# A change to a kernel

A Trainium2 kernel in raw Bass for eight cores. Each change is traced through the code before it is run; then its result is given, and at the end why.

## The inputs

From the reference program:

~~~python
kernel_name = 'mk_seq_postln_d1_jaxref_2048_572356'
def setup_inputs(seed: int = 0):
    np.random.seed(seed)
    _w = jnp.asarray
    def _L0_attn_setup():
        import jax, jax.numpy as jnp
        import numpy as np
        D_MODEL = 2048
        NHEAD = 16
        LN_EPS = 1e-05
        key = jax.random.key(seed)
        ks = jax.random.split(key, 6)
        scale = 1.0 / np.sqrt(D_MODEL)
        return {'x': jax.random.normal(ks[0], (4, 4096, D_MODEL), dtype=jnp.float32), 'Wq': jax.random.normal(ks[1], (D_MODEL, D_MODEL), dtype=jnp.float32) * scale, 'Wv': jax.random.normal(ks[2], (D_MODEL, D_MODEL), dtype=jnp.float32) * scale, 'Wg': jax.random.normal(ks[3], (D_MODEL, D_MODEL), dtype=jnp.float32) * scale, 'Wo': jax.random.normal(ks[4], (D_MODEL, D_MODEL), dtype=jnp.float32) * scale, 'beta': jnp.full((NHEAD,), -0.2, dtype=jnp.float32), 'ln_g': jnp.ones((D_MODEL,), dtype=jnp.float32), 'ln_b': jnp.zeros((D_MODEL,), dtype=jnp.float32)}
    _L0_attn_in = _L0_attn_setup()
    def _L0_ffn_setup():
        import jax, jax.numpy as jnp
        import numpy as np
        HIDDEN = 2048
        INTER = 8192
        BATCH, LOCAL_SEQ = (2, 4096)
        key = jax.random.key(seed)
        k1, k2, k3 = jax.random.split(key, 3)
        h_shard = jax.random.normal(k1, (BATCH, LOCAL_SEQ, HIDDEN), dtype=jnp.float32)
        w_gate_up = jax.random.normal(k2, (2 * INTER, HIDDEN), dtype=jnp.float32) * 0.02
        w_down = jax.random.normal(k3, (HIDDEN, INTER), dtype=jnp.float32) * 0.02
        return {'h_shard': h_shard, 'w_gate_up': w_gate_up, 'w_down': w_down}
    _L0_ffn_in = _L0_ffn_setup()
    _d = {
        "L0_attn_x": _L0_attn_in["x"],
        "L0_attn_Wq": _L0_attn_in["Wq"],
        "L0_attn_Wv": _L0_attn_in["Wv"],
        "L0_attn_Wg": _L0_attn_in["Wg"],
        "L0_attn_Wo": _L0_attn_in["Wo"],
        "L0_attn_beta": _L0_attn_in["beta"],
        "L0_attn_ln_g": _L0_attn_in["ln_g"],
        "L0_attn_ln_b": _L0_attn_in["ln_b"],
        "L0_ffn_w_gate_up": _L0_ffn_in["w_gate_up"],
        "L0_ffn_w_down": _L0_ffn_in["w_down"],
    }
    _x0 = _d["L0_attn_x"]
    _d["L0_attn_x"] = jax.random.normal(jax.random.fold_in(jax.random.key(seed), 1), (4, 2048, 2048), dtype=_x0.dtype)
    del _x0
    return _d
~~~

## The kernel

This version passes the check below. Parts that the changes do not touch are left out, as marked.

~~~python
import contextlib
import numpy as np
import concourse.bass as bass
import concourse.mybir as mybir
from concourse.bass_utils import run_bass_kernel_spmd
F32 = mybir.dt.float32
BF16 = mybir.dt.bfloat16
AF = mybir.ActivationFunctionType
ALU = mybir.AluOpType
AX = mybir.AxisListType
AP = bass.AP
D = 2048
TOK = 1024
INTER = 8192
H = 16
KT = D // 128
NCH = TOK // 128
NT = 512
NPAIR = INTER // 128
WP = 8
NW = NPAIR // WP
EPS = 1e-5
NWARM = 14
NPAN = 3 * KT - 12
RING = 8
GURING = 3
NPL = 2
WRING = 5
KB = 1024
BLOCKS = [(0, 2), (2, 7), (7, 16)]
SIDE0 = [[], [(2, 3), (3, 5), (5, 7)], [(7, 9), (9, 11), (11, 13), (13, 15), (15, 16)]]
PANELS = [4, 2, 1]
def sum_count(b, side, g):
    return g // 2 + 1 + 4 * side if b == 0 else 12 + 24 * (b - 1) + 8 * side + g + 1
def bank_of(g):
    return g % 6
def panel_slot(i):
    return i % RING
def panel_count(i):
    return i // RING + 1
def unit_of(u):
    return u % NPL, u // NPL
def prods(j):
    return 7 * (j - NPL + 1)
def wd_count(m):
    return 32 * (m // 8) + 8 * (m % 8 // 2) + 8
def wd_home(m):
    return (m % WRING, m // WRING + 1) if m < 8 * NW - 3 else (WRING + m - (8 * NW - 3), 1)
def last_bank(i):
    return (5 + i) % 8
def last_pieces(ci):
    whole = [(n * 512, 512, n) for n in range(4)]
    return whole if ci < NCH - 1 else whole[:3] + [(1536, 256, 3), (1792, 256, 3)]
ROW_CUTS = (0, 640, 1216, D)
def build_program():
    nc = bass.Bass("TRN2", target_bir_lowering=False)
    dram = lambda n, sh: nc.dram_tensor(n, sh, F32, kind="ExternalInput").ap()
# ... lines 58 to 64 left out
    wo = dram("wo", [128, KT * D])
    wgu = dram("wgu", [NPAIR * 128, 2 * KT * 128])
    wd = dram("wd", [NW * 4 * 128, WP * 512])
    beta16 = dram("beta16", [1, H])
    lng_col = dram("lng_col", [128, KT])
    lnb_col = dram("lnb_col", [128, KT])
    ln1_row = nc.dram_tensor("ln1_row", [2, TOK], F32).ap()
    out_loc = nc.dram_tensor("out_loc", [TOK, D], F32, kind="ExternalOutput").ap()
    es = contextlib.ExitStack()
    sem = lambda n: es.enter_context(nc.semaphore(n))
    small = lambda n, sh, dt: es.enter_context(nc.sbuf_tensor(n, sh, dt))
    arena = small("arena", [128, 192 * KB // 4], F32)
    base = nc.sbuf_base - 192 * KB
    RA, RB, RC, RD = base, base + 32 * KB, base + 64 * KB, base + 128 * KB
    at = lambda n, sh, dt, off: nc.alloc_sbuf_tensor_at(n, sh, dt, offset=off)
    act = at("act", [128, NCH * D], BF16, RA)
    x_f = at("x_f", [128, 2 * TOK], F32, RA)
    w_f = at("w_f", [128, 2 * 512], F32, RA + 8 * KB)
    xT = at("xT", [128, KT * TOK], BF16, RB)
    gu = at("gu", [128, GURING * 2 * D], BF16, RB)
    t1 = at("t1", [128, 2 * D], BF16, RB + 24 * KB)
    wo_s = at("wo_s", [128, KT * D], BF16, RC)
    xcar = at("xcar", [128, NCH * D], BF16, RC + 32 * KB)
    nsum = at("nsum", [128, 2 * 3072], BF16, RC)
    hbuf = at("hbuf", [128, WP * TOK], BF16, RC + 12 * KB)
    wd_s = at("wd_s", [128, WRING * 4 * 512], BF16, RC + 28 * KB)
    t6 = at("t6", [128, 2 * D], BF16, RC + 48 * KB)
    t7 = at("t7", [128, 2 * D], BF16, RC + 56 * KB)
    ring = at("ring", [128, RING * KT * 128], BF16, RD)
    part = [at("part01", [128, 16 * NT], F32, RD + 32 * KB), at("part2", [128, 8 * NT], F32, RC)]
    ring2 = at("ring2", [128, KT * 512], BF16, RC + 16 * KB)
    gate = at("gate", [128, 8 * TOK], BF16, RD + 32 * KB)
    st = at("st", [128, TOK], F32, RD + 48 * KB)
    sq = at("sq", [128, TOK], F32, RD + 52 * KB)
    s1 = at("s1", [128, TOK], F32, RD + 56 * KB)
    s2 = at("s2", [128, TOK], F32, RD + 60 * KB)
    acc = at("acc", [128, NCH * D], F32, RD)
    atmp = small("atmp", [128, 2 * TOK], F32)
    abase = nc.sbuf_base - 8 * KB
    xb = at("xb", [128, 2 * D], BF16, abase)
    xsq = at("xsq", [128, 256], F32, abase)
    sil = small("sil", [128, 2 * NT], F32)
    tmp = at("tmp", [128, 6 * NT], F32, abase)
    warm = at("warm", [128, NT], BF16, nc.sbuf_base - 4 * KB)
    wr = at("wr", [128, 128], F32, nc.sbuf_base - 4 * KB)
    sbase = nc.sbuf_base - 4 * KB
    red = at("red", [128, 64], F32, sbase)
    gat = at("gat", [32, 4 * 64], F32, sbase + 256)
    tot = at("tot", [32, 64], F32, sbase + 1280)
    lnm = at("lnm", [32, 64], F32, sbase + 1536)
    lnv = at("lnv", [32, 64], F32, sbase + 1792)
    lns = at("lns", [32, 64], F32, sbase + 2048)
    lnt = at("lnt", [32, 64], F32, sbase + 2304)
    junk = at("junk", [128, 2 * NT], F32, nc.sbuf_base - 4 * KB)
    lng = small("lng", [128, KT], F32)
    lnb = small("lnb", [128, KT], F32)
    lam = small("lam", [128, H], F32)
    ll = small("ll", [128, H], F32)
    cfl = small("cfl", [128, 1], F32)
    rcol = small("rcol", [128, NCH], F32)
    wred = small("wred", [128, NCH * H], BF16)
    x0s = small("x0s", [128, KT], BF16)
    ecol = small("ecol", [128, H * KT], BF16)
    epsc = small("epsc", [128, 1], F32)
    bns = small("bns", [128, 2 * 24], F32)
    mv = small("mv", [128, 2 * 2], F32)
    rn = small("rn", [128, 2 * 2], F32)
    fs = small("fs", [128, 2 * 16], F32)
    fm = small("fm", [128, 2 * 2], F32)
    fv = small("fv", [128, 2], F32)
    fe = small("fe", [128, 2], F32)
    fr = small("fr", [128, 2 * 2], F32)
    P = [es.enter_context(nc.psum_tensor(f"p{i}", [128, 512], F32)) for i in range(8)]
    def act_k(k, n2=None):
        if n2 is None:
            return AP(act, k * 128, [[NCH * D, 128], [D, NCH], [1, 128]])
        return AP(act, n2 * 4 * D + k * 128, [[NCH * D, 128], [D, 4], [1, 128]])
    def as_chunks(t, width, off, n):
        return AP(t, off, [[width, 128], [128, n], [1, 128]])
    d_small = sem("d_small")
    d_h = [sem(f"d_h{k}") for k in range(2)]
    d_st = [[sem(f"d_st{b}_{i}") for i in range(len(p))] for b, p in enumerate(SIDE0)]
    d_ws = [[[sem(f"d_w{b}_{e}_{i}") for i in range(4 // PANELS[b])] for e in (1, 2)] for b in range(3)]
    d_ring = [sem(f"d_ring{i}") for i in range(RING)]
    d_car, d_wo = sem("d_car"), sem("d_wo")
    d_gat, d_lnw, d_lnb = sem("d_gat"), sem("d_lnw"), sem("d_lnb")
    d_xr = [sem(f"d_xr{i}") for i in range(NCH)]
    d_tr = [sem(f"d_tr{i}") for i in range(NCH)]
    d_gu = [sem(f"d_gu{i}") for i in range(GURING)]
    d_wd = [sem(f"d_wd{i}") for i in range(WRING + 3)]
    d_out = sem("d_out")
    s_st, s_grp, s_z, s_wo = sem("s_st"), sem("s_grp"), sem("s_z"), sem("s_wo")
    s_gate, s_up, s_dn, s_prod = sem("s_gate"), sem("s_up"), sem("s_dn"), sem("s_prod")
    s_k, s_ts, s_ws = sem("s_k"), sem("s_ts"), sem("s_ws")
    s_d45, s_c21, s_d12, s_c12 = sem("s_d45"), sem("s_c21"), sem("s_d12"), sem("s_c12")
    s_c11, s_c22 = sem("s_c11"), sem("s_c22")
    s_iota, s_fsc = sem("s_iota"), sem("s_fsc")
    s_castw, s_pact, s_table = sem("s_castw"), sem("s_pact"), sem("s_table")
    s_lam, s_ll, s_wexp, s_qev, s_col = sem("s_lam"), sem("s_ll"), sem("s_wexp"), sem("s_qev"), sem("s_col")
    s_sq, s_std, s_aff, s_gsil = sem("s_sq"), sem("s_std"), sem("s_aff"), sem("s_gsil")
    s_std2, s_xb, s_fsil = sem("s_std2"), sem("s_xb"), sem("s_fsil")
    s_fsq, s_fstd, s_on2 = sem("s_fsq"), sem("s_fstd"), sem("s_on2")
    s_warm, s_castx, s_pdve = sem("s_warm"), sem("s_cast"), sem("s_pdve")
    s_x0, s_wmul, s_wred, s_e, s_scan = sem("s_x0"), sem("s_wmul"), sem("s_wred"), sem("s_e"), sem("s_scan")
    s_y, s_s1, s_s2, s_msq, s_var = sem("s_y"), sem("s_s1"), sem("s_s2"), sem("s_msq"), sem("s_var")
    s_trn, s_red, s_tot, s_mean = sem("s_trn"), sem("s_red"), sem("s_tot"), sem("s_mean")
    s_rstd, s_ln1, s_ar, s_a, s_y2 = sem("s_rstd"), sem("s_ln1"), sem("s_ar"), sem("s_a"), sem("s_y2")
    s_lnt = sem("s_lnt")
    s_wev, s_bn, s_mv, s_rs2, s_nm2 = sem("s_wev"), sem("s_bn"), sem("s_mv"), sem("s_rs2"), sem("s_nm2")
    s_accn, s_fh, s_dacc = sem("s_accn"), sem("s_fh"), sem("s_dacc")
    s_fsum, s_fmean, s_fvar, s_fsq5 = sem("s_fsum"), sem("s_fmean"), sem("s_fvar"), sem("s_fsq5")
    s_frs, s_fnm, s_on1 = sem("s_frs"), sem("s_fnm"), sem("s_on1")
    def part_of(side, g):
        t = part[side // 2]
        return t, (8 if side == 2 else 16) * NT, (8 * (side % 2) + g) * NT
    def temp(q, i):
        o = (3 * (q % 2) + i) * NT
        return tmp[:, o:o + NT]
    def half_tok(t, off, row, n):
        return AP(t, off, [[NCH * D if t is act else 2 * D, 128], [row, 4], [1, n]])
    def raw(j, block):
        o = (j % GURING) * 2 * D + block * 1024
        return gu[:, o:o + 1024]
    def wsum(j, i):
        o = (j % 2) * 3072 + i * 1024
        return nsum[:, o:o + 1024]
    def h_at(j, n2):
        o = (j % WP) * TOK + n2 * NT
        return hbuf[:, o:o + NT]
    blk = es.enter_context(nc.Block())
    @blk.sync
    def _(sy):
        for k in range(2):
            sy.dma_start(x_f[:, k * TOK:(k + 1) * TOK], x_t[:, k * TOK:(k + 1) * TOK]).then_inc(d_h[k], 16)
        sy.wait_ge(s_st, 64)
        sy.dma_start(lam[:, :], AP(beta16.tensor, 0, [[0, 128], [1, H]])).then_inc(d_small, 16)
        sy.dma_start(cfl[:, :], AP(cflag.tensor, 0, [[0, 128], [1, 1]])).then_inc(d_small, 16)
        sy.dma_start(lng[:, :], lng_col).then_inc(d_small, 16)
        sy.dma_start(lnb[:, :], lnb_col).then_inc(d_small, 16)
        sy.wait_ge(s_red, 2)
        for e in range(2):
            sy.dma_start(gat[:, e * 64:(e + 1) * 64], red[32 * e:32 * e + 32, :]).then_inc(d_gat, 16)
        sy.wait_ge(s_lnt, 1)
        sy.dma_start(AP(ln1_row.tensor, 0, [[32, 32], [TOK, 2], [1, 32]]),
                     AP(lnt, 0, [[64, 32], [32, 2], [1, 32]])).then_inc(d_lnw, 16)
        sy.wait_ge(d_lnw, 16)
        for t1, e in ((s2, 1), (s1, 0)):
            sy.dma_start(t1[:, :], AP(ln1_row.tensor, e * TOK, [[0, 128], [1, TOK]])).then_inc(d_lnb, 16)
        for ci in (2, 3, 0, 1, 4, 5, 6, 7):
            if ci < 4:
                sy.wait_ge(s_grp, {2: 60, 3: 64, 0: 68, 1: 72}[ci])
            elif ci == 4:
                sy.wait_ge(s_y2, 12)
            elif ci == 5:
                sy.wait_ge(s_y2, 16)
            sy.dma_start(acc[:, ci * D:(ci + 1) * D],
                         x_loc[ci * 128:(ci + 1) * 128, :]).then_inc(d_xr[ci], 16)
        for c in range(NCH):
            sy.wait_ge(s_wo, 4 * (c + 1))
            sy.wait_ge(s_xb, c + 1)
            sy.dma_start_transpose(AP(act, c * D, [[NCH * D, 128], [128, KT], [1, 128]]),
                                   xb[:, (c % 2) * D:(c % 2 + 1) * D]).then_inc(d_tr[c], 16)
        for ci in range(NCH):
            for e in range(2):
                sy.wait_ge(s_on1, 2 * ci + e + 1)
                sy.dma_start(out_loc[ci * 128:(ci + 1) * 128, ROW_CUTS[e]:ROW_CUTS[e + 1]],
                             acc[:, ci * D + ROW_CUTS[e]:ci * D + ROW_CUTS[e + 1]]).then_inc(d_out, 16)
        sy.wait_ge(d_out, 16 * 3 * NCH)
    @blk.gpsimd
    def _(g):
        def startup(b, i):
            k0, k1 = SIDE0[b][i]
            g.dma_start(xT[:, k0 * TOK:k1 * TOK], x_t[:, k0 * TOK:k1 * TOK]).then_inc(d_st[b][i], 16)
            g.dma_start(ring[:, k0 * 512:k1 * 512], wq0[:, k0 * 512:k1 * 512]).then_inc(d_st[b][i], 16)
        def other_side(b, side, i):
            k0, k1 = BLOCKS[b]
            n = PANELS[b] * (k1 - k0) * 128
            o = k0 * 512 + i * n
            dst = ring[:, KT * 512 + o:KT * 512 + o + n] if side == 1 else ring2[:, o:o + n]
            src = wq12[:, (side - 1) * KT * 512 + o:(side - 1) * KT * 512 + o + n]
            g.dma_start(dst, src).then_inc(d_ws[b][side - 1][i], 16)
        def panel(i):
            s = panel_slot(i)
            if i >= 8:
                g.wait_ge(s_grp, 2 * (i - 8) + 2)
            else:
                g.wait_ge(s_st, 56 if i < 4 else 64)
            g.dma_start(ring[:, s * D:(s + 1) * D],
                        wpan[i * 128:(i + 1) * 128, :]).then_inc(d_ring[s], 16)
        def carry(c):
            g.dma_start(xcar[:, c * D:(c + 1) * D],
                        x_car[c * 128:(c + 1) * 128, :]).then_inc(d_car, 16)
        for b in range(3):
            for i in range(len(SIDE0[b])):
                startup(b, i)
            for side in (1, 2):
                for i in range(4 // PANELS[b]):
                    other_side(b, side, i)
            if b == 0:
                g.iota(rcol[:, :], [[-128, NCH]], base=TOK - 1, channel_multiplier=-1,
                       allow_small_or_imprecise_dtypes=True)
                g.memset(epsc[:, :], EPS).then_inc(s_iota, 1)
        g.memset(fs[:, :], 0.0).then_inc(s_fsc, 1)
        g.wait_ge(s_fsc, 1)
        for m in range(2):
            g.memset(fs[:, m * 16 + 15:m * 16 + 16], EPS * D * D).then_inc(s_fsc, 1)
        for i in range(4):
            panel(i)
        for c in range(NCH):
            carry(c)
        panel(4)
        for i in range(5, NPAN):
            panel(i)
            if i % 2 == 1:
                k = (i - 5) // 2
                if k == 0:
                    g.wait_ge(s_pdve, sum_count(2, 2, 7))
                if k == 8:
                    g.wait_ge(s_z, 2)
                g.dma_start(wo_s[:, k * D:(k + 1) * D], wo[:, k * D:(k + 1) * D]).then_inc(d_wo, 16)
        g.wait_ge(s_grp, 72)
        def pair(j):
            if GURING <= j < GURING + NPL:
                g.wait_ge(s_up, NPL + j - GURING + 1)
            elif j >= GURING + NPL:
                g.wait_ge(s_prod, prods(j - GURING))
            g.dma_start(gu[:, (j % GURING) * 2 * D:(j % GURING + 1) * 2 * D],
                        wgu[j * 128:(j + 1) * 128, :]).then_inc(d_gu[j % GURING], 16)
        def down_piece(m):
            slot = wd_home(m)[0]
            if slot < WRING:
                if m >= WRING:
                    g.wait_ge(s_dn, wd_count(m - WRING))
                dst = wd_s[:, slot * 2048:(slot + 1) * 2048]
            else:
                i = slot - WRING
                g.wait_ge(s_prod, prods(NPAIR - 3 + i // 2))
                o = ((NPAIR - 3 + i // 2) % GURING) * 2 * D + (i % 2) * 2048
                dst = gu[:, o:o + 2048]
            r = m // 2
            g.dma_start(dst, wd[r * 128:(r + 1) * 128, (m % 2) * 2048:(m % 2 + 1) * 2048]
                        ).then_inc(d_wd[slot], 16)
        for j in range(GURING):
            pair(j)
        g.wait_ge(s_wo, 32)
        for m in range(WRING):
            down_piece(m)
        for w in range(NW):
            for jj in range(WP):
                j = w * WP + jj + GURING
                if j < NPAIR:
                    pair(j)
            for m in range(8 * w + WRING, 8 * w + WRING + 8):
                if m < 8 * NW - 3:
                    down_piece(m)
        for m in range(8 * NW - 3, 8 * NW):
            down_piece(m)
    @blk.tensor
    def _(t):
        t.wait_ge(s_warm, 1)
        for _ in range(NWARM):
            t.matmul(P[7][:, :], warm[:, 0:128], warm[:, :], start=True, stop=True)
        def startup_mm(b, side, g, k):
            p, n2 = g // 2, g % 2
            k0, k1 = BLOCKS[b]
            if side == 0:
                w = ring[:, k * 512 + p * 128:k * 512 + (p + 1) * 128]
            else:
                o = k0 * 512 + (p * (k1 - k0) + k - k0) * 128
                w = ring[:, KT * 512 + o:KT * 512 + o + 128] if side == 1 else ring2[:, o:o + 128]
            return t.matmul(P[g][:, :], w, xT[:, k * TOK + n2 * NT:k * TOK + (n2 + 1) * NT],
                            start=(k == k0), stop=(k == k1 - 1))
        def startup_bank(b, side, g):
            if side == 0 and b == 0:
                return
            b0, side0 = (b, side - 1) if side else (b - 1, 2)
            if b0 == 0 and g % 2:
                t.wait_ge(s_pact, g // 2 + 1 + 4 * side0)
            else:
                t.wait_ge(s_pdve, sum_count(b0, side0, g))
        for b in range(3):
            for k in range(*BLOCKS[b]):
                if b == 0:
                    t.wait_ge(s_castw, k + 1)
                    t.wait_ge(s_castx, 2 * k + 1)
                for i, (k0, k1) in enumerate(SIDE0[b]):
                    if k == k0:
                        t.wait_ge(d_st[b][i], 32)
                for g in ([0, 2, 4, 6, 1, 3, 5, 7] if k == 0 else range(8)):
                    if b == 0 and g == 1:
                        t.wait_ge(s_castx, 2 * k + 2)
                    if k == BLOCKS[b][0]:
                        startup_bank(b, 0, g)
                    mm = startup_mm(b, 0, g, k)
                    if k == BLOCKS[b][1] - 1:
                        mm.then_inc(s_st, 1)
            for side in (1, 2):
                for g in range(8):
                    if g % (2 * PANELS[b]) == 0:
                        t.wait_ge(d_ws[b][side - 1][g // (2 * PANELS[b])], 16)
                    startup_bank(b, side, g)
                    for k in range(*BLOCKS[b]):
                        mm = startup_mm(b, side, g, k)
                    mm.then_inc(s_st, 1)
        def panel_mm(i, g, n2, k):
            s = panel_slot(i)
            return t.matmul(P[bank_of(g)][:, :],
                            ring[:, s * D + k * 128:s * D + (k + 1) * 128],
                            xT[:, k * TOK + n2 * NT:k * TOK + (n2 + 1) * NT],
                            start=(k == 0), stop=(k == KT - 1))
        def panel_group(i, g, n2):
            for k in range(KT):
                mm = panel_mm(i, g, n2, k)
            mm.then_inc(s_grp, 1)
        def bank_free(g):
            old = g - 6
            if old < 0:
                t.wait_ge(s_pdve, sum_count(2, 2, g))
            elif old < 8:
                t.wait_ge(s_qev, old + 1)
            elif old < 40:
                t.wait_ge(s_scan, 2 * ((old - 8) // 2) + (2 if old % 2 == 0 else 1))
            else:
                t.wait_ge(s_gsil, old - 40 + 1)
        for i in range(4):
            t.wait_ge(d_ring[panel_slot(i)], 16 * panel_count(i))
            for n2 in range(2):
                g = 2 * i + n2
                bank_free(g)
                if i < 3:
                    panel_group(i, g, n2)
                    continue
                t.wait_ge(d_car, 16 * NCH)
# ... lines 398 to 410 left out
        for h in range(H):
            i = 4 + h
            t.wait_ge(d_ring[panel_slot(i)], 16 * panel_count(i))
            for e in range(2):
                g = 8 + 2 * h + e
                bank_free(g)
                if e == 1:
                    t.wait_ge(s_col, h + 1)
                panel_group(i, g, 1 - e)
        for dt in range(KT):
            i = 20 + dt
            t.wait_ge(d_ring[panel_slot(i)], 16 * panel_count(i))
            for e in range(2):
                g = 40 + 2 * dt + e
                bank_free(g)
                if dt == 0 and e == 1:
                    t.wait_ge(s_col, H + 1)
                panel_group(i, g, 1 - e)
        def wo_mm(ci, n, k):
            return t.matmul(P[(4 * ci + n) % 8][:, :],
                            act[:, ci * D + k * 128:ci * D + (k + 1) * 128],
                            wo_s[:, k * D + n * 512:k * D + (n + 1) * 512],
                            start=(k == 0), stop=(k == KT - 1))
        t.wait_ge(d_wo, 16 * KT)
        for n in range(4):
            t.wait_ge(s_gsil, [27, 28, 29, 30][n])
            for k in range(KT - 1):
                t.wait_ge(s_y2, k + 1)
                wo_mm(0, n, k)
        t.wait_ge(s_y2, KT)
        for n in range(4):
            wo_mm(0, n, KT - 1).then_inc(s_wo, 1)
        for ci in range(1, NCH):
            for n in range(4):
                idx = 4 * ci + n
                if idx >= 8:
                    t.wait_ge(s_wev, idx - 7)
                elif idx == 6:
                    t.wait_ge(s_e, H)
                elif idx == 7:
                    t.wait_ge(s_pdve, sum_count(2, 2, 7))
                for k in range(KT):
                    mm = wo_mm(ci, n, k)
                mm.then_inc(s_wo, 1)
        def unit(u):
            j, n2 = unit_of(u)
            gb, ub = P[u % 2], P[2 + u % 2]
            t.wait_ge(d_gu[j % GURING], 16)
            if u % NPL == 0:
                for c in range(4 * n2, 4 * n2 + 4):
                    t.wait_ge(d_tr[c], 16)
            if u < 2:
                t.wait_ge(s_wev, 25 + u)
            else:
                t.wait_ge(s_fsil, u - 1)
            for k in range(KT):
                mm = t.matmul(gb[:, :], raw(j, 3 if k < 8 else 1)[:, k % 8 * 128:(k % 8 + 1) * 128],
                              half_tok(act, n2 * 4 * D + k * 128, D, 128),
                              start=(k == 0), stop=(k == KT - 1))
            mm.then_inc(s_gate, 1)
            if u < 2:
                t.wait_ge(s_wev, 27 + u)
            else:
                t.wait_ge(s_fh, u - 1)
            for k in range(KT):
                mm = t.matmul(ub[:, :], raw(j, 2 if k < 8 else 0)[:, k % 8 * 128:(k % 8 + 1) * 128],
                              half_tok(act, n2 * 4 * D + k * 128, D, 128),
                              start=(k == 0), stop=(k == KT - 1))
            mm.then_inc(s_up, 1)
        def product(bank, left, right, off, row, fresh=True):
            for k in range(8):
                mm = t.matmul(P[bank][:, :], left[:, k * 128:(k + 1) * 128],
                              half_tok(right, off + k * 128, row, 128),
                              start=(fresh and k == 0), stop=(k == 7),
                              skip_group_check=not fresh)
            mm.then_inc(s_prod, 1)
        def quad(j):
            q = j - NPL
            old = 2 * NPL + 2 * (q - 1)
            t.wait_ge(d_gu[j % GURING], 16 * (j // GURING + 1))
            t.wait_ge(s_ws, 3 * (q + 1))
            if q:
                t.wait_ge(s_k, 2 * (q - 1) + 1)
            else:
                t.wait_ge(s_fsil, 3)
            product(0, wsum(j, 0), act, 0, D)
            if q:
                t.wait_ge(s_k, 2 * (q - 1) + 2)
            else:
                t.wait_ge(s_fsil, 4)
            product(1, wsum(j, 1), act, 4 * D + 1024, D)
            t.wait_ge(s_fh, old + 1)
            if not q:
                t.wait_ge(s_ts, 4)
            product(2, raw(j, 0), act, 1024, D)
            if q:
                t.wait_ge(s_fsil, old + 2)
            else:
                t.wait_ge(s_fh, 4)
            product(3, wsum(j, 2), t1, 0, 1024)
            if q:
                t.wait_ge(s_fh, old + 2)
            else:
                t.wait_ge(s_wev, 29)
                t.wait_ge(s_ts, 5)
            product(4, raw(j, 3), act, 4 * D, D)
            t.wait_ge(s_d12, q + 1)
            product(3, raw(j, 1), t7, 0, 1024, fresh=False)
            t.wait_ge(s_c12, q + 1)
            product(4, raw(j, 2), t6, 0, 1024, fresh=False)
        def down_rhs(w, n, kk, c0, cw):
            slot = wd_home(8 * w + 2 * n + kk // 4)[0]
            o = kk % 4 * 512 + c0
            if slot < WRING:
                return wd_s[:, slot * 2048 + o:slot * 2048 + o + cw]
            i = slot - WRING
            o += ((NPAIR - 3 + i // 2) % GURING) * 2 * D + (i % 2) * 2048
            return gu[:, o:o + cw]
        def down_group(w, bank, ci, n, c0, cw):
            for kk in range(WP):
                if ci == 0 and kk % 4 == 0:
                    slot, count = wd_home(8 * w + 2 * n + kk // 4)
                    t.wait_ge(d_wd[slot], 16 * count)
                mm = t.matmul(P[bank][:, 0:cw], hbuf[:, kk * TOK + ci * 128:kk * TOK + (ci + 1) * 128],
                              down_rhs(w, n, kk, c0, cw), start=(kk == 0), stop=(kk == WP - 1))
            mm.then_inc(s_dn, 1)
        for u in range(2 * NPL):
            unit(u)
        for w in range(NW):
            for j in range(max(w * WP, NPL), (w + 1) * WP):
                quad(j)
            t.wait_ge(s_fh, 2 * WP * (w + 1) - 1)
            if w < NW - 1:
                for n in range(4):
                    for ci in range(NCH):
                        q = 32 * w + 8 * n + ci
                        if n == 0 and ci == 4:
                            t.wait_ge(s_fh, 2 * WP * (w + 1))
                        if q < 3:
                            t.wait_ge(s_wev, 32)
                        else:
                            t.wait_ge(s_dacc, q - 2)
                        down_group(w, 5 + q % 3, ci, n, 0, 512)
                continue
            for ci in range(NCH):
                for pi, (c0, cw, n) in enumerate(last_pieces(ci)):
                    i = 4 * ci + pi
                    if i < 3:
                        t.wait_ge(s_dacc, 32 * w)
                    elif i < 8:
                        t.wait_ge(s_fh, 2 * WP * NW)
                        t.wait_ge(s_fsil, 2 * WP * NW)
                    else:
                        t.wait_ge(s_dacc, 32 * w + i - 7)
                    down_group(w, last_bank(i), ci, n, c0 % 512, cw)
    @blk.scalar
    def _(sc):
        for k in range(2):
            sc.dma_start(w_f[:, k * 512:(k + 1) * 512], wq0[:, k * 512:(k + 1) * 512]).then_inc(d_h[k], 16)
        sc.wait_ge(s_warm, 1)
        sc.activation(junk[:, 512:513], warm[:, 0:1], AF.Copy).then_inc(s_table, 1)
# ... lines 572 to 591 left out
        def column(h):
            if h == 0:
                sc.wait_ge(s_grp, 7)
            else:
                sc.wait_ge(s_grp, 8 + 2 * h)
            if h < H:
                sc.wait_ge(s_e, h + 1)
            col = AP(xT, 0, [[KT * TOK, 128], [TOK, KT]])
            src = ecol[:, h * KT:(h + 1) * KT] if h < H else x0s[:, :]
            sc.activation(col, src, AF.Copy).then_inc(s_col, 1)
        def square(h):
            sc.wait_ge(s_y, h + 1)
            if h >= 2:
                sc.wait_ge(s_s2, h - 1)
            dst = s2 if h == 0 else sq
            sc.activation(as_chunks(dst, TOK, 0, NCH), act_k(h), AF.Square).then_inc(s_sq, 1)
# ... lines 608 to 614 left out
        def silu(dt):
            for e in range(2):
                gi, n2 = 2 * dt + e, 1 - e
                if dt >= 8:
                    sc.wait_ge(s_y2, dt - 7)
                sc.wait_ge(s_grp, 40 + gi + 1)
                off = (dt % 8) * TOK + n2 * NT
                sc.activation(gate[:, off:off + NT], P[bank_of(40 + gi)][:, :],
                              AF.Silu).then_inc(s_gsil, 1)
        def affine(k):
            sc.wait_ge(s_a, k + 1)
            if k >= 2:
                sc.wait_ge(s_y2, k - 1)
            dst = st if k % 2 == 0 else sq
            sc.activation(dst[:, :], atmp[:, (k % 2) * TOK:(k % 2 + 1) * TOK], AF.Identity,
                          scale=lng[:, k:k + 1], bias=lnb[:, k:k + 1]).then_inc(s_aff, 1)
# ... lines 631 to 643 left out
        def ln2(c):
            m = (c % 2) * 2
            sc.wait_ge(s_mv, c + 1)
            sc.activation(rn[:, m:m + 1], mv[:, m + 1:m + 2], AF.Sqrt,
                          bias=epsc[:, 0:1]).then_inc(s_std2, 1)
            sc.wait_ge(s_nm2, c + 1)
            if c >= 2:
                sc.wait_ge(d_tr[c - 2], 16)
            sc.activation(xb[:, (c % 2) * D:(c % 2 + 1) * D], acc[:, c * D:(c + 1) * D], AF.Identity,
                          scale=rn[:, m:m + 1], bias=rn[:, m + 1:m + 2]).then_inc(s_xb, 1)
        def ffn_silu(u):
            sc.wait_ge(s_gate, u + 1)
            if u >= 2:
                sc.wait_ge(s_fh, u - 1)
            sc.activation(sil[:, (u % 2) * NT:(u % 2 + 1) * NT], P[u % 2][:, :],
                          AF.Silu).then_inc(s_fsil, 1)
        def quad_act(q):
            sc.wait_ge(s_prod, 7 * q + 1)
            if q >= 2:
                sc.wait_ge(s_c22, q - 1)
            elif q == 0:
                sc.wait_ge(d_tr[6], 16)
                sc.wait_ge(d_tr[7], 16)
            sc.activation(temp(q, 0), P[0][:, :], AF.Copy).then_inc(s_k, 1)
            sc.wait_ge(s_prod, 7 * q + 2)
            if q:
                sc.wait_ge(s_fh, 2 * NPL + 2 * (q - 1) if q >= 2 else 2 * NPL)
            sc.activation(temp(q, 1), P[1][:, :], AF.Copy).then_inc(s_k, 1)
            sc.wait_ge(s_c12, q + 1)
            sc.activation(temp(q, 1), temp(q, 1), AF.Silu).then_inc(s_fsil, 1)
            sc.wait_ge(s_c11, q + 1)
            sc.activation(temp(q, 2), P[3][:, :], AF.Silu).then_inc(s_fsil, 1)
        for c in range(NCH):
            ln2(c)
        for u in range(2 * NPL):
            ffn_silu(u)
        for q in range(NPAIR - NPL):
            quad_act(q)
        sc.wait_ge(s_fsc, 3)
# ... lines 683 to 704 left out
    def _(v):
# ... lines 706 to 746 left out
        for h in range(H):
            v.scalar_tensor_tensor(ecol[:, h * KT:(h + 1) * KT],
                                   AP(P[6], h, [[512, 128], [H, KT]]), lam[:, h:h + 1],
                                   x0s[:, :], ALU.mult, ALU.add).then_inc(s_e, 1)
        v.wait_ge(s_qev, 8)
        v.wait_ge(s_pdve, sum_count(2, 2, 7))
        for h in range(H):
# ... lines 754 to 757 left out
            v.tensor_tensor_scan(st[:, 0:NT], decay, P[bank_of(8 + 2 * h + 1)][:, :], 0.0,
                                 ALU.mult, ALU.add).then_inc(s_scan, 1)
            v.wait_ge(s_scan, 2 * h + 1)
            v.tensor_tensor_scan(st[:, NT:TOK], decay, P[bank_of(8 + 2 * h)][:, :],
                                 st[:, NT - 1:NT], ALU.mult, ALU.add).then_inc(s_scan, 1)
            v.wait_ge(s_scan, 2 * h + 2)
            v.tensor_mul(act_k(h), act_k(h), as_chunks(st, TOK, 0, NCH)).then_inc(s_y, 1)
# ... lines 765 to 779 left out
        v.wait_ge(s_s2, H - 2)
        v.tensor_add(s2[:, :], s2[:, :], sq[:, :]).then_inc(s_s2, 1)
        v.wait_ge(s_s2, H - 1)
        v.transpose(atmp[:, TOK:2 * TOK], s2[:, :]).then_inc(s_trn, 1)
        for e in range(2):
            v.wait_ge(s_trn, e + 1)
            v.tensor_reduce(red[:, e * 32:(e + 1) * 32], AP(atmp, e * TOK, [[2 * TOK, 128], [32, 32], [1, 32]]),
                            AX.X, ALU.add).then_inc(s_red, 1)
        v.wait_ge(d_gat, 64)
        v.tensor_reduce(tot[:, :], AP(gat, 0, [[256, 32], [1, 64], [64, 4]]), AX.X, ALU.add).then_inc(s_tot, 1)
        v.wait_ge(s_tot, 1)
        v.tensor_scalar_mul(lnm[:, :], tot[:, :], 1.0 / D).then_inc(s_mean, 1)
        v.wait_ge(s_mean, 1)
        v.tensor_mul(tot[:, 0:32], lnm[:, 0:32], lnm[:, 0:32]).then_inc(s_msq, 1)
        v.wait_ge(s_msq, 1)
        v.tensor_sub(lnv[:, 0:32], lnm[:, 32:64], tot[:, 0:32]).then_inc(s_var, 1)
        v.wait_ge(s_std, 1)
        v.reciprocal(lns[:, 32:64], lnv[:, 32:64]).then_inc(s_rstd, 1)
        v.wait_ge(s_rstd, 1)
        v.scalar_tensor_tensor(lns[:, 0:32], lnm[:, 0:32], -1.0, lns[:, 32:64],
                               ALU.mult, ALU.mult).then_inc(s_ln1, 1)
        v.wait_ge(s_ln1, 1)
        v.transpose(lnt[:, :], lns[:, :]).then_inc(s_lnt, 1)
        v.wait_ge(d_lnb, 32)
        def normalise(k):
            if k >= 2:
                v.wait_ge(s_aff, k - 1)
            a = as_chunks(atmp, 2 * TOK, (k % 2) * TOK, NCH)
            v.tensor_mul(a, act_k(k), as_chunks(s2, TOK, 0, NCH)).then_inc(s_ar, 1)
            v.wait_ge(s_ar, k + 1)
            v.tensor_add(a, a, as_chunks(s1, TOK, 0, NCH)).then_inc(s_a, 1)
        normalise(0)
        for k in range(KT):
            if k + 1 < KT:
                normalise(k + 1)
            v.wait_ge(s_aff, k + 1)
            v.wait_ge(s_gsil, 2 * k + 2)
            src = st if k % 2 == 0 else sq
            v.tensor_mul(act_k(k), as_chunks(src, TOK, 0, NCH),
                         as_chunks(gate, 8 * TOK, (k % 8) * TOK, NCH)).then_inc(s_y2, 1)
        for ci in range(NCH):
            m = ci % 2
            v.wait_ge(d_xr[ci], 16)
            for n in range(4):
                idx = 4 * ci + n
                sl = acc[:, ci * D + n * 512:ci * D + (n + 1) * 512]
                v.wait_ge(s_wo, idx + 1)
                v.tensor_add(sl, P[idx % 8][:, :], sl).then_inc(s_wev, 1)
                v.wait_ge(s_wev, idx + 1)
                v.bn_stats(bns[:, m * 24 + n * 6:m * 24 + n * 6 + 6], sl).then_inc(s_bn, 1)
            v.wait_ge(s_bn, 4 * ci + 4)
            if ci >= 2:
                v.wait_ge(s_std2, ci - 1)
            v.bn_aggr(mv[:, 2 * m:2 * m + 2], bns[:, m * 24:m * 24 + 24]).then_inc(s_mv, 1)
            v.wait_ge(s_std2, ci + 1)
            v.reciprocal(rn[:, 2 * m:2 * m + 1], rn[:, 2 * m:2 * m + 1]).then_inc(s_rs2, 1)
            v.wait_ge(s_rs2, ci + 1)
            v.scalar_tensor_tensor(rn[:, 2 * m + 1:2 * m + 2], mv[:, 2 * m:2 * m + 1], -1.0,
                                   rn[:, 2 * m:2 * m + 1], ALU.mult, ALU.mult).then_inc(s_nm2, 1)
            v.wait_ge(s_xb, ci + 1)
            v.wait_ge(s_nm2, ci + 1)
            v.tensor_scalar(acc[:, ci * D:(ci + 1) * D], acc[:, ci * D:(ci + 1) * D],
                            rn[:, 2 * m:2 * m + 1], rn[:, 2 * m + 1:2 * m + 2],
                            ALU.mult, ALU.add).then_inc(s_accn, 1)
        def down_sum(q, ci, n):
            sl = acc[:, ci * D + n * 512:ci * D + (n + 1) * 512]
            v.wait_ge(s_dn, q + 1)
            if q < 32:
                v.wait_ge(s_accn, NCH)
            else:
                v.wait_ge(s_dacc, q - 31)
            v.tensor_add(sl, sl, P[5 + q % 3][:, :]).then_inc(s_dacc, 1)
        def weight_sums(j):
            q = j - NPL
            v.wait_ge(d_gu[j % GURING], 16 * (j // GURING + 1))
            if q >= 2:
                v.wait_ge(s_prod, prods(j - 2))
            r = (j % GURING) * 2 * D
            o = (j % 2) * 3072
            v.tensor_add(nsum[:, o:o + 2048], gu[:, r:r + 2048], gu[:, r + 2048:r + 4096]).then_inc(s_ws, 1)
            v.tensor_add(wsum(j, 2), raw(j, 0), raw(j, 3)).then_inc(s_ws, 1)
            v.wait_ge(s_ws, 3 * q + 1)
            v.tensor_sub(gu[:, r + 1024:r + 3072], gu[:, r + 1024:r + 3072],
                         AP(gu, r, [[GURING * 2 * D, 128], [3072, 2], [1, 1024]])).then_inc(s_ws, 1)
        B11, B12 = half_tok(act, 0, D, 1024), half_tok(act, 4 * D, D, 1024)
        B21, B22 = half_tok(act, 1024, D, 1024), half_tok(act, 4 * D + 1024, D, 1024)
        def plain_mul(u):
            j, n2 = unit_of(u)
            v.wait_ge(s_up, u + 1)
            v.wait_ge(s_fsil, u + 1)
            v.tensor_mul(h_at(j, n2), sil[:, (u % 2) * NT:(u % 2 + 1) * NT],
                         P[2 + u % 2][:, :]).then_inc(s_fh, 1)
        def quad_sums(j):
            q = j - NPL
            if q and j + 1 < NPAIR:
                weight_sums(j + 1)
            v.wait_ge(s_k, 2 * q + 2)
            v.wait_ge(s_prod, 7 * q + 3)
            v.tensor_sub(temp(q, 2), P[2][:, :], temp(q, 1)).then_inc(s_d45, 1)
            v.tensor_add(P[2][:, :], P[2][:, :], temp(q, 0)).then_inc(s_c21, 1)
            v.wait_ge(s_prod, 7 * q + 4)
            v.wait_ge(s_c21, q + 1)
            v.tensor_sub(temp(q, 0), P[3][:, :], temp(q, 0)).then_inc(s_d12, 1)
            v.wait_ge(s_prod, 7 * q + 5)
            v.wait_ge(s_d45, q + 1)
            v.tensor_add(temp(q, 1), P[4][:, :], temp(q, 1)).then_inc(s_c12, 1)
            if q == 0:
                weight_sums(j + 1)
            v.wait_ge(s_prod, 7 * q + 6)
            v.tensor_add(P[3][:, :], P[3][:, :], temp(q, 2)).then_inc(s_c11, 1)
            if j % WP == 0:
                v.wait_ge(s_dn, 32 * (j // WP))
            v.wait_ge(s_c21, q + 1)
            v.wait_ge(s_fsil, 2 * NPL + 2 * q + 2)
            v.tensor_mul(h_at(j, 0), temp(q, 2), P[2][:, :]).then_inc(s_fh, 1)
            v.wait_ge(s_prod, 7 * q + 7)
            v.wait_ge(s_d12, q + 1)
            v.tensor_add(P[4][:, :], P[4][:, :], temp(q, 0)).then_inc(s_c22, 1)
            v.wait_ge(s_c22, q + 1)
            v.tensor_mul(h_at(j, 1), temp(q, 1), P[4][:, :]).then_inc(s_fh, 1)
        v.wait_ge(s_wo, 32)
        plain_mul(0)
        for c in range(NCH):
            v.wait_ge(d_tr[c], 16)
        v.tensor_add(t1[:, :], B11, B22).then_inc(s_ts, 1)
        weight_sums(NPL)
        plain_mul(1)
        v.tensor_add(t6[:, :], B11, B12).then_inc(s_ts, 1)
        v.tensor_add(t7[:, :], B21, B22).then_inc(s_ts, 1)
        plain_mul(2)
        plain_mul(3)
        v.tensor_sub(B21, B21, B11).then_inc(s_ts, 1)
        v.tensor_sub(B12, B12, B22).then_inc(s_ts, 1)
        for w in range(NW):
            for j in range(max(w * WP, NPL), (w + 1) * WP):
                quad_sums(j)
            if w < NW - 1:
                for i in range(32):
                    down_sum(32 * w + i, i % 8, i // 8)
        v.wait_ge(s_fsc, 3)
        for ci in range(NCH):
            m = ci % 2
            pieces = last_pieces(ci)
            for pi, (c0, cw, n) in enumerate(pieces):
                q = 32 * (NW - 1) + 4 * ci + pi
                if ci >= 2:
                    v.wait_ge(s_fsum, ci - 1)
                sl = acc[:, ci * D + c0:ci * D + c0 + cw]
                v.wait_ge(s_dn, q + 1)
                v.wait_ge(s_dacc, 32 * (NW - 2) + 8 * n + ci + 1)
                v.scalar_tensor_tensor(sl, P[last_bank(4 * ci + pi)][:, 0:cw], 1.0, sl, ALU.mult, ALU.add,
                                       accum_out=fs[:, m * 16 + pi:m * 16 + pi + 1]).then_inc(s_dacc, 1)
            v.wait_ge(s_dacc, 32 * (NW - 1) + 4 * ci + len(pieces))
            if len(pieces) > 4:
                v.scalar_tensor_tensor(xsq[:, 0:cw], sl, float(D), sl, ALU.mult, ALU.mult,
                                       accum_out=fs[:, m * 16 + 12:m * 16 + 13]).then_inc(s_fsq5, 1)
                v.wait_ge(s_fsq5, 1)
            v.wait_ge(s_fsq, 4 * ci + 4)
            v.tensor_reduce(fm[:, 2 * m:2 * m + 2], AP(fs, m * 16, [[32, 128], [8, 2], [1, 8]]),
                            AX.X, ALU.add).then_inc(s_fsum, 1)
            v.wait_ge(s_fsum, ci + 1)
            v.scalar_tensor_tensor(fv[:, m:m + 1], fm[:, 2 * m:2 * m + 1], fm[:, 2 * m:2 * m + 1],
# ... lines 942 to 955 left out
_NC_CACHE = {}
def _get_nc():
    if "nc" not in _NC_CACHE:
        _NC_CACHE["nc"] = build_program()
    return _NC_CACHE["nc"]
def _panels(w, width):
    K, N = w.shape
    return w.reshape(K // 128, 128, N // width, width).transpose(2, 1, 0, 3).reshape(
        (N // width) * 128, (K // 128) * width)
# ... lines 965 to 994 left out
def kernel(L0_attn_x, L0_attn_Wq, L0_attn_Wv, L0_attn_Wg, L0_attn_Wo,
           L0_attn_beta, L0_attn_ln_g, L0_attn_ln_b,
           L0_ffn_w_gate_up, L0_ffn_w_down):
    B, S, _ = L0_attn_x.shape
# ... lines 999 to 1012 left out
~~~

## The check

Each version is built for the chip and then run in the instruction-level simulator with its race detector on. The run must end, and the outputs must be finite and agree with the reference within bounds. A version can fail by a data race, a semaphore race, a deadlock, NaN or inf, wrong values, a read of memory that it has not written, or a refusal by the build. The simulator fills memory that was never written with NaN and refuses most reads of bytes that still belong to an earlier tile.

## Change 1, to the kernel above

~~~diff
--- before.py
+++ after.py
@@ -155,7 +155,7 @@
     d_out = sem("d_out")
     s_st, s_grp, s_z, s_wo = sem("s_st"), sem("s_grp"), sem("s_z"), sem("s_wo")
     s_gate, s_up, s_dn, s_prod = sem("s_gate"), sem("s_up"), sem("s_dn"), sem("s_prod")
-    s_k, s_ts, s_ws = sem("s_k"), sem("s_ts"), sem("s_ws")
+    s_k, s_ts, s_ws, s_gs = sem("s_k"), sem("s_ts"), sem("s_ws"), sem("s_gs")
     s_d45, s_c21, s_d12, s_c12 = sem("s_d45"), sem("s_c21"), sem("s_d12"), sem("s_c12")
     s_c11, s_c22 = sem("s_c11"), sem("s_c22")
     s_iota, s_fsc = sem("s_iota"), sem("s_fsc")
@@ -304,16 +304,24 @@
             r = m // 2
             g.dma_start(dst, wd[r * 128:(r + 1) * 128, (m % 2) * 2048:(m % 2 + 1) * 2048]
                         ).then_inc(d_wd[slot], 16)
+        def diagonal_sum(j):
+            q = j - NPL
+            g.wait_ge(d_gu[j % GURING], 16 * (j // GURING + 1))
+            if q >= 2:
+                g.wait_ge(s_prod, prods(j - 2))
+            g.tensor_tensor(wsum(j, 2), raw(j, 0), raw(j, 3), ALU.add).then_inc(s_gs, 1)
         for j in range(GURING):
             pair(j)
         g.wait_ge(s_wo, 32)
         for m in range(WRING):
             down_piece(m)
+        diagonal_sum(NPL)
         for w in range(NW):
             for jj in range(WP):
                 j = w * WP + jj + GURING
                 if j < NPAIR:
                     pair(j)
+                    diagonal_sum(j)
             for m in range(8 * w + WRING, 8 * w + WRING + 8):
                 if m < 8 * NW - 3:
                     down_piece(m)
@@ -488,7 +496,8 @@
             q = j - NPL
             old = 2 * NPL + 2 * (q - 1)
             t.wait_ge(d_gu[j % GURING], 16 * (j // GURING + 1))
-            t.wait_ge(s_ws, 3 * (q + 1))
+            t.wait_ge(s_ws, 2 * (q + 1))
+            t.wait_ge(s_gs, q + 1)
             if q:
                 t.wait_ge(s_k, 2 * (q - 1) + 1)
             else:
@@ -857,8 +866,8 @@
             r = (j % GURING) * 2 * D
             o = (j % 2) * 3072
             v.tensor_add(nsum[:, o:o + 2048], gu[:, r:r + 2048], gu[:, r + 2048:r + 4096]).then_inc(s_ws, 1)
-            v.tensor_add(wsum(j, 2), raw(j, 0), raw(j, 3)).then_inc(s_ws, 1)
-            v.wait_ge(s_ws, 3 * q + 1)
+            v.wait_ge(s_ws, 2 * q + 1)
+            v.wait_ge(s_gs, q + 1)
             v.tensor_sub(gu[:, r + 1024:r + 3072], gu[:, r + 1024:r + 3072],
                          AP(gu, r, [[GURING * 2 * D, 128], [3072, 2], [1, 1024]])).then_inc(s_ws, 1)
         B11, B12 = half_tok(act, 0, D, 1024), half_tok(act, 4 * D, D, 1024)
~~~

### Trace

1. The diff, hunk by hunk.
   - Semaphore `s_gs` is added.
   - GpSimd gets `diagonal_sum(j)`. It reads `raw(j, 0)` and `raw(j, 3)` in `gu`, writes `wsum(j, 2)` in `nsum`, waits on `d_gu` and `s_prod`, and increments `s_gs`. It is called once for j=2 before the window loop, then after every `pair(j)` in that loop.
   - `quad(j)` on TensorE waits `s_ws >= 2(q+1)` and `s_gs >= q+1` in place of `s_ws >= 3(q+1)`.
   - `weight_sums(j)` on VectorE loses the add into `wsum(j, 2)`. Its wait becomes `s_ws >= 2q+1` plus `s_gs >= q+1` before the in-place `tensor_sub`.

2. Operand legality. `nsum` and `gu` are both BF16 tensors in SBUF and no operand is in PSUM, which the Trainium skill's GPSIMD page says that engine cannot touch. `raw(j, block)` and `wsum(j, i)` are [128, 1024] slices from partition 0, so the shapes agree. An elementwise add of two inputs is an operation that page gives for GpSimd, at about half of VectorE's rate. No space is added; one semaphore is.

3. Counts of `s_ws`. Each `weight_sums` now increments it twice: the wide add, then the sub.
   - For q=0 the wide add gives 1, the wait is 1, and the sub gives 2; `quad(2)` waits 2.
   - For q=1 the values are 3, 3 and 4; `quad(3)` waits 4.
   - For q=61 (j=63) the wait is 123, and `quad` waits 124.
   
   `s_gs` is raised once for j=2, then for j=3 to 63, so q+1 names `diagonal_sum(j)` exactly. The counts agree.

4. Are the inputs of the Pool add safe? `g.wait_ge(d_gu[j % GURING], 16 * (j // GURING + 1))` gives 16 on slot 2 for j=2, 32 on slot 0 for j=3 and 64 on slot 1 for j=10. Each is the full count of the DMA that filled that slot. VectorE's sub writes elements r+1024 to r+3072, blocks 1 and 2, while the Pool add reads blocks 0 and 3. These are disjoint, and the sub waits on `s_gs` besides. Refilling the slot is `pair(j+3)`, which waits `prods(j)`; `quad(j)` had waited on `s_gs` before its first product. Reads of the inputs are closed.

5. Is the output safe? `wsum(j, 2)` occupies elements 2048 to 3071 of half j%2 of `nsum`, over the start of `wo_s`.
   - For j=2 the Pool queue has passed `g.wait_ge(s_wo, 32)`, so every Wo matmul is complete. j=3 uses the other half under the same cover.
   - For j=4 the half was read by `quad(2)`; the wait is `prods(2)` = 7, which is all seven products of q=0.
   
   The reader is `product(3, wsum(j, 2), t1, 0, 1024)`, after `s_gs >= q+1`. No race is found.

6. Could the waits at startup lock? On Pool, `pair(0)` to `pair(2)`, `s_wo >= 32` and `down_piece(0)` to `down_piece(4)` need nothing new, since the `s_dn` wait applies only for m >= 5. `diagonal_sum(2)` then runs, giving `s_gs`=1, which VectorE's `weight_sums(2)` needs before `plain_mul(1)`. Next, `pair(3)` waits `s_up >= 3`. Unit 2's up product needs `s_fh >= 1`, from `plain_mul(0)`, issued earlier on VectorE; its gate needs `s_fsil >= 1`. `pair(4)` waits `s_up >= 4`; unit 3 needs `s_fh >= 2`, from `plain_mul(1)`, behind `weight_sums(2)`, whose `s_gs` is already given. `diagonal_sum(4)` waits 7, from `quad(2)`, whose needs `s_ws >= 2` and `s_gs >= 1` are met. Startup proceeds.

7. A middle trip within window 0. `diagonal_sum(5)` waits `prods(3)` = 14, the same value that `pair(6)` after it waits for. `diagonal_sum(j)` waits `prods(j-2)` and `pair(j+1)` waits `prods(j+1-3)`, the same number. So inside a window the Pool queue is held no further by `s_prod` than its next pair would hold it. On VectorE, `quad_sums(5)` calls `weight_sums(6)`, which needs `s_gs >= 5`, from `diagonal_sum(6)` after `prods(4)`: earlier work. This stretch closes.

8. The last trip of window 0. With w=0 and jj=7, j = 0 + 7 + 3 = 10.
   - `pair(10)` waits `prods(7)` = 7*6 = 42. Quads 2 to 7 are six quads, 42 products, so it passes at the end of the window's quads.
   - `diagonal_sum(10)` has q=8, so it executes `g.wait_ge(s_prod, prods(j - 2))` with `prods(8)` = 49. That needs all seven products of `quad(8)`.
   
   The next item on the Pool queue is no longer a pair but `for m in range(8 * w + WRING, 8 * w + WRING + 8)`, namely `down_piece(5)` to `down_piece(12)`. The equality of step 7 gives no cover here. Can `quad(8)` complete before those pieces are issued?

9. TensorE's order: for w=0 it runs quads 2 to 7, waits `s_fh >= 15`, then runs all down groups of window 0. `quad(8)` is in w=1 and stands after them. In `down_group`, for ci=0, the piece is m = 8w + 2n + kk//4.
   - n=0 uses m=0 and 1, and n=1 uses m=2 and 3; both are loaded.
   - n=2 uses m=4 (slot 4, count 1), loaded, then at kk=4 m=5: `wd_home(5)` = (5 % 5, 5 // 5 + 1) = (0, 2). TensorE waits `d_wd[0] >= 32`.
   
   Only `down_piece(0)` has been issued to slot 0, so `d_wd[0]` is 16. The second increment comes from `down_piece(5)`.

10. Does another route release the cycle? `down_piece` is issued only on the GpSimd queue, after `diagonal_sum(10)`. That wait sits in the same instruction stream, and a later DMA is not started past it. `s_prod` is incremented only in `product`, called only from `quad`, and stands at 42. TensorE cannot pass the wait in program order. VectorE is in `down_sum` waiting for `s_dn`, which stops at 16, the groups of n=0 and n=1; it drives neither semaphore.

    The cycle is therefore: Pool waits for product 49; product 49 is behind `d_wd[0] >= 32`; that needs `down_piece(5)`, behind Pool's wait. Before the change Pool reached `down_piece(5)` with only `prods(7)` required, and `wd_count(0)` = 8 is met by the n=0 groups.

11. Weighing. The operands, the counts and the memory order all close. The window boundary does not: the stop of steps 8 to 10 depends on no timing and is met in the first window on every schedule. The forecast is a deadlock, with Pool at `s_prod >= 49` and TensorE at `d_wd[0] >= 32`.

Verdict before the run: it deadlocks (chance of passing: 2 in 100).

### Result

The version deadlocked.

~~~text
DeadlockException: Deadlock detected!
simulate(): machine quiescent with 5 timeline(s) still parked — deadlock:
  Core 0: PE waits for PL, PL waits for PE.
  Core 0: PE is stuck at I-3948 (EventSemaphore, just before kernel.py:543): d_wd0 (Sem157) is 16 and must be >= 32. PL I-356 (DMACopy, kernel.py:305) would add 16, but comes 3 instructions after I-353, where PL is stuck; 11 more instructions would add to it.
  Core 0: PL is stuck at I-353 (EventSemaphore, just before kernel.py:312): s_prod (Sem173) is 42 and must be >= 49. PE I-4101 (Matmult, kernel.py:490) would add 1, but comes 153 instructions after I-3948, where PE is stuck; 391 more instructions would add to it.
  Core 0: DVE is stuck at I-12005 (EventSemaphore, just before kernel.py:860): s_dn (Sem172) is 16 and must be >= 17. PE I-3952 (Matmult, kernel.py:543) would add 1, but comes 4 instructions after I-3948, where PE is stuck; 240 more instructions would add to it.
  Core 0: ACT is stuck at I-10276 (EventSemaphore, just before kernel.py:676): s_prod (Sem173) is 42 and must be >= 43. PE I-4101 (Matmult, kernel.py:490) would add 1, but comes 153 instructions after I-3948, where PE is stuck; 391 more instructions would add to it.
  Core 0: SP is stuck at I-135 (EventSemaphore, just before kernel.py:230): s_on1 (Sem241) is 0 and must be >= 1. DVE I-14110 (TensorScalarPtr, kernel.py:961) would add 1, but comes 2105 instructions after I-12005, where DVE is stuck; 15 more instructions would add to it.
~~~

## Trying a fix

Steps 8 to 10 found this fault: Pool stops at `s_prod` 42 of 49 in `diagonal_sum(10)`, while PE stops at `d_wd0` 16 of 32. The repair must issue `down_piece(5)` to `down_piece(12)` before that sum, at every window boundary.

~~~diff
--- before.py
+++ after.py
@@ -322,8 +322,11 @@
                 if j < NPAIR:
                     pair(j)
-                    diagonal_sum(j)
+                    if jj < WP - 1:
+                        diagonal_sum(j)
             for m in range(8 * w + WRING, 8 * w + WRING + 8):
                 if m < 8 * NW - 3:
                     down_piece(m)
+            if w < NW - 1:
+                diagonal_sum((w + 1) * WP + GURING - 1)
         for m in range(8 * NW - 3, 8 * NW):
             down_piece(m)
~~~

The window's pieces wait for at most `s_dn >= 32 * (w + 1)`, which needs no held sum. The moved sums are j=10, 18 to 58; each still precedes `pair(j + 1)`, so `s_gs` keeps its order. `weight_sums(10)` first needs its sum in `quad_sums(9)`, after window 0's down sums. Window 7 ends its sums at j=63. The remaining risk is a race hidden by the early stop, but the `s_gs` and `s_prod` waits order both buffers. Chance of passing: 93 in 100.

The patched version passed the check.

The run confirms that the deadlock is gone with the sums kept on Pool; the patched version was not run on a chip. The try's "must issue `down_piece(5)` to `down_piece(12)`" is stricter than needed: window 0 reads no piece above 7. The patch cures the fault and makes the sum wait for no further down group, since `quad(8)` follows those down groups anyway. The sum could also stand right after `down_piece(8 * w + 7)`.

## Why change 1 failed

The rule comes from the code and the message: each engine's stream takes its waits in order, so a wait holds back every DMA behind it. Before the change, the window's own quads satisfied the last product wait ahead of the down pieces. The Trainium skill's hang page names unsatisfiable semaphore waits as a cause of hangs, so a chip would hang too (not run).

The trace in hindsight. The forecast was right, and steps 8 to 10 decided it; they hold as the message prints them. The message also confirms step 10's `s_dn` at 16. The operand, count and race findings of steps 2 to 5 are not tested by the deadlocked run beyond window 0; the patched version, which keeps the same `diagonal_sum` body and `s_gs` waits, supports them in the simulator. Step 10's claim that `s_prod` is incremented nowhere but in `product` leaned on the left-out lines; the message's count of increments still to come, 1 + 391 = 392, is the 56 quads from 8 to 63 at seven products each, and agrees with it.

To carry over. When waiting work is added to a queue that also issues DMAs, compare its wait with that of the next item behind it at each loop's end: a wait for the next window's products must not stand ahead of DMAs that the current window consumes.
